# A change to a kernel

A Trainium2 kernel in Tile. Each change is traced through the code before it is run; then its result is given, and at the end why.

## The inputs

From the reference program:

~~~python
kernel_name = 'mk_gps_d4_gnn_r16_6a2144'
~~~

The reference program's inputs, by name, type and shape:

~~~text
x: float32 [3125, 256]
src: int32 [100000]
dst: int32 [100000]
edge_type_7: int32 [100000]
edge_weight: float32 [100000]
edge_weight1: float32 [100000, 1]
L0_gnn_W_src: float32 [256, 256]
L0_gnn_b_src: float32 [256]
L0_gnn_W_dst: float32 [256, 256]
L0_gnn_b_dst: float32 [256]
L0_gnn_attn: float32 [256]
L0_mix_w_qkv: float32 [256, 768]
L0_mix_b_qkv: float32 [768]
L0_mix_kln_g: float32 [32]
L0_mix_kln_b: float32 [32]
L0_mix_vln_g: float32 [32]
L0_mix_vln_b: float32 [32]
L0_mix_w1: float32 [256, 256]
L0_mix_b1: float32 [256]
L0_mix_w2: float32 [256, 256]
L0_mix_b2: float32 [256]
L0_ffn_sW1: float32 [256, 256]
L0_ffn_sb1: float32 [256]
L0_ffn_sW2: float32 [256, 128]
L0_ffn_sb2: float32 [128]
L0_ffn_sW3: float32 [128, 256]
L0_ffn_sb3: float32 [256]
L0_ffn_eW1: float32 [4, 256, 128]
L0_ffn_eb1: float32 [4, 128]
L0_ffn_eW2: float32 [4, 128, 64]
L0_ffn_eb2: float32 [4, 64]
L0_ffn_eW3: float32 [4, 64, 256]
L0_ffn_eb3: float32 [4, 256]
L0_ffn_gW: float32 [256, 4]
L0_ffn_gb: float32 [4]
L1_gnn_weights: float32 [1792, 256]
L1_mix_kln_weight: float32 [8, 1, 32]
L1_mix_kln_bias: float32 [8, 1, 32]
L1_mix_vln_weight: float32 [8, 1, 32]
L1_mix_vln_bias: float32 [8, 1, 32]
L1_ffn_Wr: float32 [256, 8]
L1_ffn_br: float32 [8]
L1_ffn_W1: float32 [8, 256, 512]
L1_ffn_b1: float32 [8, 512]
L1_ffn_W2: float32 [8, 512, 256]
L1_ffn_b2: float32 [8, 256]
L1_ffn_gamma: float32 [256]
L1_ffn_beta: float32 [256]
L2_gnn_W: float32 [256, 256]
L2_gnn_bias: float32 [256]
L2_gnn_gamma: float32 [256]
L2_gnn_beta: float32 [256]
L2_mix_Wqkv: float32 [768, 256]
L2_mix_ln1_g: float32 [256]
L2_mix_ln1_b: float32 [256]
L2_mix_W1: float32 [256, 256]
L2_mix_b1: float32 [256]
L2_mix_W2: float32 [256, 256]
L2_mix_b2: float32 [256]
L2_mix_ln2_g: float32 [256]
L2_mix_ln2_b: float32 [256]
L2_ffn_Wr: float32 [256, 8]
L2_ffn_br: float32 [8]
L2_ffn_ln_g: float32 [8, 256]
L2_ffn_ln_b: float32 [8, 256]
L2_ffn_W1: float32 [8, 256, 1024]
L2_ffn_b1: float32 [8, 1024]
L2_ffn_W2: float32 [8, 1024, 256]
L2_ffn_b2: float32 [8, 256]
L3_gnn_W: float32 [256, 256]
L3_gnn_att_src: float32 [4, 64]
L3_gnn_att_dst: float32 [4, 64]
L3_gnn_We: float32 [1, 256]
L3_gnn_att_edge: float32 [4, 64]
L3_gnn_bias: float32 [256]
L3_gnn_gamma: float32 [256]
L3_gnn_beta: float32 [256]
L3_mix_Wqkv: float32 [256, 768]
L3_mix_Wproj: float32 [256, 256]
L3_mix_bproj: float32 [256]
L3_mix_ln_g: float32 [256]
L3_mix_ln_b: float32 [256]
L3_mix_Wg1: float32 [256, 64]
L3_mix_bg1: float32 [64]
L3_mix_Wg2: float32 [64, 256]
L3_mix_bg2: float32 [256]
L3_ffn_Wr: float32 [256, 8]
L3_ffn_br: float32 [8]
L3_ffn_W1: float32 [8, 256, 256]
L3_ffn_b1: float32 [8, 256]
L3_ffn_g1: float32 [8, 256]
L3_ffn_be1: float32 [8, 256]
L3_ffn_m1: float32 [8, 256]
L3_ffn_v1: float32 [8, 256]
L3_ffn_W2: float32 [8, 256, 256]
L3_ffn_b2: float32 [8, 256]
L3_ffn_g2: float32 [8, 256]
L3_ffn_be2: float32 [8, 256]
L3_ffn_m2: float32 [8, 256]
L3_ffn_v2: float32 [8, 256]
L3_ffn_Wo: float32 [8, 256, 256]
L3_ffn_bo: float32 [8, 256]
~~~

## The kernel

This version passes the check below. Parts that the changes do not touch are left out, as marked.

~~~python
from contextlib import ExitStack
import concourse.bass as bass
import concourse.tile as tile
from concourse import mybir
from concourse._compat import with_exitstack
F32 = mybir.dt.float32
BF16 = mybir.dt.bfloat16
I32 = mybir.dt.int32
AF = mybir.ActivationFunctionType
ALU = mybir.AluOpType
AX = mybir.AxisListType
PSUM = bass.MemoryType.PSUM
DRAM = bass.MemoryType.DRAM
N = 3125
D = 256
E = 100000
BS = 125
NB = N // BS
P = 128
# ... lines 20 to 25 left out
W = NSLOT
# ... lines 27 to 63 left out
def drip(k, ins, amount):
    if k.drip is not None:
        k.drip(ins, amount)
# ... lines 67 to 94 left out
        ps = k.mm.tile([P, 512], F32, name="mm")
# ... lines 96 to 140 left out
            pk = k.agg.tile([P, 4, P], F32, name="agg")
# ... lines 142 to 155 left out
        st = nc.gpsimd.indirect_dma_start(
            out=rec_d, out_offset=bass.IndirectOffsetOnAxis(ap=pos_i[:, c:c + 1], axis=0),
            in_=recs[:, c, :], in_offset=None)
        tc.declare_no_dep(st.ins, group=key, reason="each edge has a place of its own")
# ... lines 160 to 204 left out
    nc.vector.tensor_scalar(s.off, blk, float(D), None, op0=ALU.mult)
# ... lines 206 to 217 left out
def segment_total(k, pool, s, x, H, op, out):
    nc = k.nc
    ident = 0.0 if op == "sum" else -BIG
    o0, o1 = (ALU.mult, ALU.add) if op == "sum" else (ALU.add, ALU.max)
# ... lines 222 to 276 left out
def prepare_edges(k, keep):
# ... lines 278 to 323 left out
    with k.tc.tile_pool(name="lists", bufs=1) as pool:
        for o, rec in ((d, rec_d), (s, rec_s)):
# ... lines 326 to 346 left out
            o.idx = own.tile([P, W], I32, name=o.name + "_idx")
            nc.vector.tensor_copy(o.idx, fc)
            recf = recx.bitcast(F32)
            if o is d:
                for n, i in (("ew", 2), ("ew1", 3)):
# ... lines 352 to 354 left out
            else:
# ... lines 356 to 370 left out
                for n in ("idx", "lo", "off", "w"):
# ... lines 372 to 390 left out
def load_bcast(k, pool, ap, rows, name):
    m = ap.shape[0]
    t = pool.tile([rows, m], F32, name=name)
    k.nc.sync.dma_start(t, bass.AP(tensor=ap.tensor, offset=ap.offset, ap=[[0, rows], [1, m]]))
# ... lines 395 to 403 left out
    st = pool.tile([BS, nb, 6], F32, name="ln_st")
# ... lines 405 to 413 left out
def layer_norm(k, pool, dst, src, nb=NB, eps=1e-5, g=None, b=None):
# ... lines 415 to 419 left out
    if g is not None:
        nc.vector.tensor_tensor(dst, dst, g[:, None, :].to_broadcast([BS, nb, D]), op=ALU.mult)
        nc.vector.tensor_tensor(dst, dst, b[:, None, :].to_broadcast([BS, nb, D]), op=ALU.add)
def transposed(k, dst, src, nb=NB, g=None, b=None):
    nc = k.nc
    for b0 in range(0, nb, 4):
        n = min(4, nb - b0)
        for c in range(2):
# ... lines 428 to 432 left out
            if g is None:
# ... lines 434 to 438 left out
    ps = psum(k)
# ... lines 440 to 444 left out
def mm_n(k, xt, n0, w, extra=()):
    ps = psum(k)
    C, m = w.shape[1], w.shape[2]
    pairs = [(xt[:, c, n0:n0 + BS], w[:, c, :]) for c in range(C)] + list(extra)
    for i, (a, b) in enumerate(pairs):
# ... lines 450 to 456 left out
        return k.nc.scalar.activation(out, ps, AF.Relu, bias=bias)
    return k.nc.vector.tensor_scalar(out, ps, bias, 0.0, op0=ALU.add, op1=ALU.max)
# ... lines 459 to 469 left out
def top2(k, pool, p, R, B, E):
# ... lines 471 to 474 left out
    for i in range(2):
# ... lines 476 to 487 left out
        got.append((o, v))
    return got
def combine(k, pool, got, w1, w2, R, B, E):
    nc = k.nc
    (o1, _), (o2, _) = got
    w = pool.tile([R, B, E], F32, name="gate_w")
    nc.vector.tensor_tensor(w, o1, bc(w1[:, :, None], [R, B, E]), op=ALU.mult)
# ... lines 495 to 508 left out
    ps = psum(k)
# ... lines 510 to 517 left out
def gate_t(k, w, E):
    wt = k.big.tile([E, N], F32, name="gate_t", tag="A")
# ... lines 520 to 537 left out
def gather(k, out, table, idx):
    k.nc.gpsimd.indirect_dma_start(out=out, out_offset=None, in_=table,
                                   in_offset=bass.IndirectOffsetOnAxis(ap=idx, axis=0))
def aggregate(k, gp, s, table, w, acc):
# ... lines 542 to 544 left out
    for g in range(s.ng):
        ps = k.agg.tile([P, 512], F32, name="agg")
        for j in range(GS):
            sl = g * GS + j
            G = gp.tile([P, D], F32, name="rows", bufs=6)
            gather(k, G, table, s.idx[:, sl:sl + 1])
            S = gp.tile([P, BS], F32, name="hot", bufs=4)
            nc.vector.tensor_scalar(S, k.iota[:, :BS], s.lo[:, sl:sl + 1], w[:, sl:sl + 1],
                                    op0=ALU.is_equal, op1=ALU.mult)
            nc.tensor.matmul(ps[:BS, :D], S, G, start=j == 0, stop=j == GS - 1)
# ... lines 555 to 560 left out
def accumulate(k, s, g, acc, ps, before):
    nc = k.nc
    d = acc[:, bass.ds(block_offset(k, nc.vector, s, g, before), D)]
    before.append(nc.vector.tensor_tensor(d, d, ps, op=ALU.add))
def rows_out(k, dram, b, tile_ap):
    k.nc.sync.dma_start(dram[b * BS:(b + 1) * BS, :], tile_ap)
def layer0(k):
    nc, tc, I = k.nc, k.tc, k.ins
    d = k.d
    with tc.tile_pool(name="l0g", bufs=1) as gp:
        a = gp.tile([P, W], F32, name="edge_a")
        xn, xt = k.fresh_norm(gp)
        el_d = k.dpool.tile([N, D], F32, name="el_d")
        er = k.big.tile([BS, NB * D], F32, name="A")
        with tc.tile_pool(name="l0e", bufs=1) as ep:
            wsd = ep.tile([P, 2, 512], F32, name="wsd")
            bsd = ep.tile([1, 512], F32, name="bsd")
            for i, n in enumerate(("src", "dst")):
# ... lines 579 to 583 left out
            for b in range(NB):
# ... lines 585 to 587 left out
                rows_out(k, el_d, b, el)
                nc.vector.tensor_copy(er[:, b * D:(b + 1) * D], ps[:, D:])
            attention0(k, gp, ep, el_d, er, attn, a)
        acc = k.big.tile([BS, NB * D], F32, name="A")
        with tc.tile_pool(name="l0m", bufs=1) as mp:
            aggregate(k, gp, d, el_d, a, acc)
# ... lines 594 to 596 left out
def attention0(k, gp, ep, el_d, er, attn, a):
# ... lines 598 to 601 left out
    for g in range(d.ng):
        r = block_offset(k, nc.tensor, d, g, prods)
        for j in range(GS):
            sl = g * GS + j
            G = gp.tile([P, D], F32, name="rows", bufs=6)
            gather(k, G, el_d, d.idx[:, sl:sl + 1])
            S = gp.tile([P, BS], F32, name="hot", bufs=4)
            nc.vector.tensor_scalar(S, k.iota[:, :BS], d.lo[:, sl:sl + 1], None,
                                    op0=ALU.is_equal)
            pt = k.tp.tile([P, 512], F32, name="tp")
            nc.tensor.transpose(pt[:BS, :P], S, k.ident)
            ST = ep.tile([BS, P], F32, name="hot_t", bufs=2)
            nc.scalar.copy(ST, pt[:BS, :P])
            pe = k.agg.tile([P, 512], F32, name="agg")
            mm = nc.tensor.matmul(pe[:, :D], ST, er[:, bass.ds(r, D)], start=True, stop=True)
            t = ep.tile([P, D], F32, name="msg", bufs=2)
            nc.vector.tensor_tensor(t, pe[:, :D], G, op=ALU.add)
# ... lines 619 to 622 left out
        prods.append(mm)
# ... lines 624 to 642 left out
def kv_blocks(k, mp, pkv, mask, scale):
    out = []
    for m in range(2):
        t = mp.tile([P, P], F32, name=f"bd{m}")
        k.nc.vector.scalar_tensor_tensor(t, pkv[m][:, :P], scale, mask, op0=ALU.mult,
                                         op1=ALU.mult)
        out.append(t)
    return out
def mix0(k, mp, xn, xt):
# ... lines 652 to 655 left out
    for c in range(2):
        rows = wqkv[c * P:(c + 1) * P, :]
        for t, dst in ((0, wq[:, c, :]), (1, wkv[:, c, :D]), (2, wkv[:, c, D:])):
            nc.sync.dma_start(dst.rearrange("p (h d) -> p h d", d=32), head_view(rows, t))
# ... lines 660 to 665 left out
        ps = psum(k)
# ... lines 667 to 670 left out
    for i, n in enumerate(("kln_g", "vln_g", "kln_b", "vln_b")):
# ... lines 672 to 680 left out
    for b0 in range(0, NB, 2):
        n = min(2, NB - b0)
        G = n * 16
# ... lines 684 to 690 left out
        center_heads(k, mp, v, m[:, :G], G)
        r = mp.tile([BS, 32], F32, name="kv_r", bufs=2)
        var_heads(k, mp, v, r[:, :G], G)
        nc.vector.tensor_scalar(r[:, :G], r[:, :G], 1.0 / 32, 1e-5, op0=ALU.mult, op1=ALU.add)
        nc.scalar.activation(r[:, :G], r[:, :G], AF.Sqrt)
        nc.vector.reciprocal(r[:, :G], r[:, :G])
        nc.vector.tensor_tensor(v, v, bc(r[:, :G, None], [BS, G, 32]), op=ALU.mult)
# ... lines 698 to 706 left out
    for n0, nn in NT:
# ... lines 708 to 710 left out
        for m in range(2):
            drip(k, nc.scalar.activation(q[:, m, :nn], mm_t(k, wq, m * P, P, xt, n0, nn),
                                         AF.Identity, bias=bq[:, m:m + 1]), 2.0)
        for m in range(2):
            ps = psum(k)
            nc.tensor.matmul(ps[:, :nn], bd[m], q[:, m, :nn], start=True, stop=True)
            drip(k, nc.vector.tensor_tensor(ret[:, m, :nn], ps[:, :nn], xt[:, m, n0:n0 + nn],
                                            op=ALU.add), 1.0)
        for f in range(2):
            drip(k, nc.scalar.activation(h[:, f, :nn], mm_t(k, w1, f * P, P, ret, 0, nn), AF.Gelu,
                                         bias=b1[:, f:f + 1]), 2.0)
        for j in range(nn // BS):
            b = n0 // BS + j
            ps = mm_n(k, h, j * BS, w2, [bias_row(k, b2)])
            drip(k, add_to_x(k, mp, b, ps, None if xn is None else xn[:, b, :]), 2.0)
def add_to_x(k, mp, b, ps, other):
    nc = k.nc
    r = nc.vector.tensor_tensor(k.x[:, b, :], k.x[:, b, :], ps, op=ALU.add)
    if other is not None:
        nc.vector.tensor_tensor(k.x[:, b, :], k.x[:, b, :], other, op=ALU.add)
    return r
def center_heads(k, mp, v, m, G):
# ... lines 733 to 735 left out
    nc.vector.tensor_tensor(v, v, bc(m[:, :, None], [BS, G, 32]), op=ALU.subtract)
def var_heads(k, mp, v, r, G):
    sq = mp.tile([BS, 32, 32], F32, name="kv_sq", bufs=2)
    k.nc.scalar.activation(sq[:, :G, :], v, AF.Square)
    k.nc.vector.tensor_reduce(r, sq[:, :G, :], AX.X, ALU.add)
def ffn0(k):
    nc, tc, I = k.nc, k.tc, k.ins
    E = 4
    with tc.tile_pool(name="f0", bufs=1) as fp:
# ... lines 745 to 769 left out
        for n0, nn in NT:
            h1 = fp.tile([P, 2, 500], F32, name="h1", bufs=2)
            h2 = fp.tile([P, 1, 500], F32, name="h2", bufs=2)
            for f in range(2):
                drip(k, relu(k, h1[:, f, :nn], mm_t(k, sw1, f * P, P, xt, n0, nn),
                             sb1[:, f:f + 1]), 2.0)
            drip(k, relu(k, h2[:, 0, :nn], mm_t(k, sw2, 0, P, h1, 0, nn), sb2[:, 0:1]), 2.0)
            g2 = fp.tile([64, E, 500], F32, name="g2", bufs=2)
            for e in range(E):
                g1 = fp.tile([P, 1, 500], F32, name="g1", bufs=2)
                drip(k, relu(k, g1[:, 0, :nn], mm_t(k, ew1[e], 0, P, xt, n0, nn),
                             eb1[:, e:e + 1]), 2.0)
                drip(k, relu(k, g2[:, e, :nn], mm_t(k, ew2[e], 0, 64, g1, 0, nn),
                             eb2[:, e:e + 1]), 1.0)
            for j in range(nn // BS):
                b = n0 // BS + j
# ... lines 786 to 798 stand in the diff
    T = 7
    with tc.tile_pool(name="l1g", bufs=1) as gp:
        for n in ("idx", "lo", "off", "w"):
            setattr(s, n, fetch(k, gp, s, n))
# ... lines 803 to 820 left out
        acc = k.big.tile([BS, NB * D], F32, name="A")
# ... lines 822 to 826 left out
def mix1(k, mp, xn, xt):
# ... lines 828 to 832 left out
    for b0 in range(0, NB, 2):
        n = min(2, NB - b0)
        G = n * 8
# ... lines 836 to 839 left out
        nc.vector.tensor_reduce(m[:, :G], xv, AX.X, ALU.add)
        nc.vector.tensor_scalar(m[:, :G], m[:, :G], 1.0 / 32, None, op0=ALU.mult)
        nc.vector.tensor_tensor(v, xv, bc(m[:, :G, None], [BS, G, 32]), op=ALU.subtract)
        r = mp.tile([BS, 32], F32, name="kv_r", bufs=2)
        var_heads(k, mp, v, r[:, :G], G)
        nc.vector.tensor_scalar(r[:, :G], r[:, :G], 1.0 / 31, None, op0=ALU.mult)
        nc.scalar.activation(r[:, :G], r[:, :G], AF.Sqrt)
        nc.vector.tensor_scalar(r[:, :G], r[:, :G], 1e-5, None, op0=ALU.add)
        nc.vector.reciprocal(r[:, :G], r[:, :G])
        nc.vector.tensor_tensor(v, v, bc(r[:, :G, None], [BS, G, 32]), op=ALU.mult)
        kv = mp.tile([BS, 2, 2, D], F32, name="kv", bufs=2)
        for i, t in enumerate("kv"):
# ... lines 852 to 863 left out
        ps = psum(k)
# ... lines 865 to 868 left out
def ffn1(k):
    nc, tc, I = k.nc, k.tc, k.ins
    E, F, FT = 8, 512, 4
    cap = -(-N * 5 // (4 * E))
    with tc.tile_pool(name="f1", bufs=1) as fp:
# ... lines 874 to 881 left out
        ps = psum(k)
# ... lines 883 to 901 left out
        for i in range(2):
# ... lines 903 to 906 left out
            rows = fp.tile([P, 1 + 2 + FT], F32, name="rowsf")
            nc.vector.tensor_copy(rows[:, 0:1], ex)
            for c in range(2 + FT):
                size, off = (D, c) if c < 2 else (F, c - 2)
                nc.vector.tensor_scalar(rows[:, 1 + c:2 + c], ex, float(size), float(off * P),
                                        op0=ALU.mult, op1=ALU.add)
                nc.vector.tensor_tensor(rows[:, 1 + c:2 + c], rows[:, 1 + c:2 + c], k.part,
                                        op=ALU.add)
            ri = fp.tile([P, 1 + 2 + FT], I32, name=f"rowsi{i}")
            nc.vector.tensor_copy(ri, rows)
            a = fp.tile([P, 2, F], F32, name=f"w1_{i}")
            for c in range(2):
                gather(k, a[:, c, :], w1r, ri[:, 1 + c:2 + c])
            b = fp.tile([P, FT, D], F32, name=f"w2_{i}")
            b1t = fp.tile([P, FT], F32, name=f"b1_{i}")
            for c in range(FT):
                gather(k, b[:, c, :], w2r, ri[:, 3 + c:4 + c])
                gather(k, b1t[:, c:c + 1], b1r, ri[:, 3 + c:4 + c])
            b2t = fp.tile([P, D], F32, name="b2t")
            gather(k, b2t, I["L1_ffn_b2"], ri[:, 0:1])
# ... lines 927 to 931 left out
            w1.append(a)
            w2.append(b)
            b1.append(b1t)
# ... lines 935 to 951 left out
def layer2(k):
    nc, tc, I = k.nc, k.tc, k.ins
    d = k.d
    with tc.tile_pool(name="l2g", bufs=1) as gp:
# ... lines 956 to 961 left out
        with tc.tile_pool(name="l2e", bufs=1) as ep:
            ew = fetch(k, ep, d, "ew")
            to_col(k, ewc, ew)
            tot = ep.tile([P, 1, W], F32, name="edge_t")
            segment_total(k, ep, d, ew[:, None, :], 1, "sum", tot)
            deg_d = k.dpool.tile([P * W, 1], F32, name="deg_d")
            nc.sync.dma_start(deg_d.rearrange("(p f) o -> p (f o)", p=P), tot[:, 0, :])
            for b in range(NB):
                gather(k, deg[:, b:b + 1], deg_d, d.selfpos[:, b:b + 1])
# ... lines 971 to 978 left out
        h_d = k.dpool.tile([N, D], F32, name="h_d")
        for b in range(NB):
            ps = mm_n(k, xt, b * BS, w)
            h = gp.tile([BS, D], F32, name="hrow", bufs=3)
            nc.scalar.activation(h, ps, AF.Copy, scale=dinv[:, b:b + 1])
            rows_out(k, h_d, b, h)
        acc = k.big.tile([BS, NB * D], F32, name="A")
        with tc.tile_pool(name="l2m", bufs=1) as mp:
            aggregate(k, gp, d, h_d, ewc, acc)
            mix2(k, mp, xn, xt)
        av = acc.rearrange("p (b d) -> p b d", d=D)
        for b in range(NB):
            nc.vector.scalar_tensor_tensor(av[:, b, :], av[:, b, :], dinv[:, b:b + 1],
                                           xn[:, b, :], op0=ALU.mult, op1=ALU.add)
        nc.vector.tensor_tensor(av, av, bc(bias[:, None, :], [BS, NB, D]), op=ALU.add)
        layer_norm(k, gp, av, av, NB, 1e-5, gam, bet)
        nc.vector.tensor_tensor(k.x, k.x, av, op=ALU.add)
# ... lines 996 to 1000 left out
    nc.vector.tensor_scalar(t, ps, 0.0, None, op0=ALU.min)
    nc.scalar.activation(t, t, AF.Exp)
    nc.vector.scalar_tensor_tensor(out, ps, 0.0, t, op0=ALU.max, op1=ALU.add)
def mix2(k, mp, xn, xt):
# ... lines 1005 to 1008 left out
    for dst, ap in ((wqkv, I["L2_mix_Wqkv"]), (w1, I["L2_mix_W1"]), (w2, I["L2_mix_W2"])):
        for o0 in range(0, ap.shape[0], D):
            raw = mp.tile([P, 2, D], F32, name="raw")
            nc.sync.dma_start(raw, ap[o0:o0 + D, :].rearrange("(a p) c -> p a c", p=P))
            for c in range(2):
# ... lines 1014 to 1017 left out
                evac(k, dst[:, c, o0:o0 + D], pt[:, :D])
# ... lines 1019 to 1025 left out
        ps = mm_n(k, xt, b * BS, wqkv[:, :, D:])
# ... lines 1027 to 1035 left out
    for m in range(2):
# ... lines 1037 to 1040 left out
        bd.append(t)
    for n0, nn in NT:
# ... lines 1043 to 1072 left out
        xb = k.x[:, b0:b0 + nb, :]
        nc.vector.tensor_tensor(xb, xb, x1[:, :nb, :], op=ALU.add)
# ... lines 1075 to 1128 left out
def ffn2(k):
# ... lines 1130 to 1140 left out
    with tc.tile_pool(name="f2", bufs=1) as fp:
# ... lines 1142 to 1189 left out
        with tc.tile_pool(name="f2w", bufs=2) as wp:
            before = []
            for g in range(NG2):
# ... lines 1193 to 1199 left out
                before.append(nc.sync.dma_start(w2, w2r[:, bass.ds(r, 2), :, :]))
# ... lines 1201 to 1224 left out
        with tc.tile_pool(name="f2y", bufs=6) as yp:
            for b in range(NB):
                for a, v in enumerate((v1, v2)):
                    yr = yp.tile([BS, D], F32, name="yr")
                    gather(k, yr, ys_d, pos[:, a * NB + b:a * NB + b + 1])
                    nc.vector.scalar_tensor_tensor(k.x[:, b, :], yr, v[:, b:b + 1], k.x[:, b, :],
                                                   op0=ALU.mult, op1=ALU.add)
def layer3(k):
# ... lines 1233 to 1235 left out
    with tc.tile_pool(name="l3g", bufs=1) as gp:
# ... lines 1237 to 1242 left out
        xp_d = k.dpool.tile([N, D], F32, name="xp_d")
        with tc.tile_pool(name="l3e", bufs=1) as ep:
            attention3(k, gp, ep, w, xt, xp_d, al)
        acc = k.big.tile([BS, NB * D], F32, name="A")
        with tc.tile_pool(name="l3m", bufs=1) as mp:
            nc.vector.memset(acc, 0.0)
            adds = []
            for g in range(d.ng):
                ps = k.agg.tile([P, 512], F32, name="agg")
                for j in range(GS):
                    sl = g * GS + j
                    G = gp.tile([P, D], F32, name="rows", bufs=6)
                    gather(k, G, xp_d, d.idx[:, sl:sl + 1])
                    S = gp.tile([P, BS], F32, name="hot", bufs=4)
# ... lines 1257 to 1265 left out
        av = acc.rearrange("p (b d) -> p b d", d=D)
        nc.vector.tensor_tensor(av, av, bc(bias[:, None, :], [BS, NB, D]), op=ALU.add)
        layer_norm(k, gp, av, av, NB, 1e-5, gam, bet)
        nc.vector.tensor_tensor(av, av, xn, op=ALU.add)
        nc.vector.scalar_tensor_tensor(k.x, av, 0.0, k.x, op0=ALU.max, op1=ALU.add)
    ffn3(k)
def attention3(k, gp, ep, w, xt, xp_d, al):
# ... lines 1273 to 1275 left out
    rows = {n: load_bcast(k, ep, I["L3_gnn_" + n].rearrange("a b -> (a b)"), P, n)
# ... lines 1277 to 1290 left out
        ps = mm_n(k, xt, b * BS, w)
# ... lines 1292 to 1299 left out
        st = nc.gpsimd.indirect_dma_start(
            out=ad_d, out_offset=bass.IndirectOffsetOnAxis(ap=d.selfpos[:, b:b + 1], axis=0),
            in_=a_d[:, b, :], in_offset=None)
        tc.declare_no_dep(st.ins, group="scatter_a", reason="each node has a place of its own")
# ... lines 1304 to 1319 left out
    for sl in range(d.ng * GS):
        gather(k, col[:, sl, :], as_d, d.idx[:, sl:sl + 1])
    L = k.big.tile([P, H, W], F32, name="A")
# ... lines 1323 to 1344 left out
def mix3(k, mp, xn, xt):
# ... lines 1346 to 1359 left out
    for i, (n0, nn) in enumerate(NT):
# ... lines 1361 to 1384 left out
    for m in range(2):
# ... lines 1386 to 1389 left out
        bd.append(t)
    for n0, nn in NT:
# ... lines 1392 to 1409 left out
        for j in range(nb):
            ps = mm_n(k, gt, j * BS, wp, [bias_row(k, bp)])
            xb = k.x[:, b0 + j, :]
            nc.vector.tensor_tensor(xb, xb, ps, op=ALU.add)
def ffn3(k):
    nc, tc, I = k.nc, k.tc, k.ins
    E = 8
    with tc.tile_pool(name="f3", bufs=1) as fp:
# ... lines 1418 to 1421 left out
        st = []
        for i in "12":
# ... lines 1424 to 1436 left out
            st.append((c["g"], c["b"]))
# ... lines 1438 to 1441 left out
        for e in range(E):
            ws = []
            for n in ("W1", "W2", "Wo"):
                t = fp.tile([P, 2, D], F32, name="w_" + n, bufs=2)
                nc.sync.dma_start(t, I["L3_ffn_" + n][e].rearrange("(c p) m -> p c m", p=P))
                ws.append(t)
            for n0, nn in NT:
                a, a0 = xt, n0
                for i in range(2):
                    h = fp.tile([P, 2, 500], F32, name=f"h{i}", bufs=2)
                    for f in range(2):
                        nc.scalar.activation(h[:, f, :nn], mm_t(k, ws[i], f * P, P, a, a0, nn),
                                             AF.Relu, scale=st[i][0][:, e, f:f + 1],
                                             bias=st[i][1][:, e, f:f + 1])
                    a, a0 = h, 0
                for j in range(nn // BS):
                    b = n0 // BS + j
                    xb = k.x[:, b, :]
                    if e == 0:
                        pb = psum(k)[:BS, :D]
                        nc.tensor.matmul(pb, wt[:, b * BS:(b + 1) * BS], bo, start=True, stop=True)
                        nc.vector.tensor_tensor(xb, xb, pb, op=ALU.add)
                    ps = mm_n(k, a, j * BS, ws[2])
                    nc.vector.scalar_tensor_tensor(xb, ps, w[:, b, e:e + 1], xb, op0=ALU.mult,
                                                   op1=ALU.add)
                    if e == E - 1:
                        nc.sync.dma_start(k.out[b * BS:(b + 1) * BS, :], xb)
NS = NB
OV = 12
SL = NS + OV
# ... lines 1472 to 1476 left out
GQ = 4
# ... lines 1478 to 1506 left out
def fixed_places(k, pool):
# ... lines 1508 to 1575 left out
    ov = t_("ov")
    nc.vector.tensor_scalar(ov, rank, 32.5, None, op0=ALU.is_gt)
    To = t_("To", 1)
    nc.vector.scalar_tensor_tensor(junk, ov, 1.0, last, op0=ALU.mult, op1=ALU.mult, accum_out=To)
    caro = carries(k, pool, To, whole, 1)
    orank = t_("orank")
    nc.vector.tensor_tensor_scan(orank, m, ov, caro, op0=ALU.mult, op1=ALU.add)
    nc.vector.tensor_tensor(orank, orank, rank, op=ALU.subtract)
    nc.vector.tensor_tensor(orank, orank, ov, op=ALU.mult)
# ... lines 1585 to 1597 left out
    nc.vector.tensor_scalar(slot, shi, -1.0, float(NS), op0=ALU.mult, op1=ALU.add)
    nc.vector.tensor_tensor(slot, slot, ov, op=ALU.mult)
# ... lines 1600 to 1605 left out
    nc.vector.scalar_tensor_tensor(code, shi, float(P), slo, op0=ALU.mult, op1=ALU.add)
# ... lines 1607 to 1609 left out
    nc.vector.scalar_tensor_tensor(code, code, float(P), lo, op0=ALU.mult, op1=ALU.add)
# ... lines 1611 to 1614 left out
    for j in range(NB):
        nc.vector.scalar_tensor_tensor(junk, shi, float(j), ov, op0=ALU.is_equal, op1=ALU.mult,
                                       accum_out=V[:, 28 + j:29 + j])
    ps = psum(k)
# ... lines 1619 to 1635 left out
def place(k, keep):
    nc, tc = k.nc, k.tc
    e = k.e = Ctx()
    e.ew = keep.tile([P, NB, SL], F32, name="e_ew")
# ... lines 1640 to 1646 left out
    with tc.tile_pool(name="place", bufs=1) as pool:
# ... lines 1648 to 1651 left out
        for i in range(NB):
# ... lines 1653 to 1657 left out
            loads.append(nc.sync.dma_start(
# ... lines 1659 to 1673 left out
            for w, t in enumerate((code, e.ew, e.ew1)):
                nc.scalar.copy(t[:, i, :], ps[:, w * SL:(w + 1) * SL])
    with tc.tile_pool(name="decode", bufs=1) as pool:
# ... lines 1677 to 1691 left out
        e.idx = keep.tile([P, NB, SL], I32, name="e_idx")
        nc.vector.scalar_tensor_tensor(y, sh, float(BS), sl, op0=ALU.mult, op1=ALU.add)
        nc.vector.tensor_copy(e.idx, y)
# ... lines 1695 to 1717 left out
def hot_rows(k, pool, dram, i, s0, n, dt, name, bufs):
    raw = pool.tile([P, GQ * P], BF16, name=name + "_r", bufs=bufs)
    bcast_rows(k, raw[:, :n * P], dram, i, s0, n)
    t = pool.tile([P, GQ * P], dt, name=name, bufs=bufs)
# ... lines 1722 to 1734 left out
    return t
def quarter_reduce(k, pool, x, H, op, out):
    nc = k.nc
    t = pool.tile([P, H, 32], F32, name="qr_t", bufs=2)
# ... lines 1739 to 1744 stand in the diff
    nc.scalar.copy(parts[0], t)
    r = pool.tile(list(t.shape), F32, name="sr_r", bufs=3)
    nc.vector.tensor_tensor(r, t, parts[0], op=ALU.subtract)
    nc.scalar.copy(parts[1], r)
    nc.vector.tensor_tensor(parts[2], r, parts[1], op=ALU.subtract)
def tables0(k, xt, el3):
    nc, I = k.nc, k.ins
    el_d = k.dpool.tile([N, ZW], F32, name="el_d")
    er3_d = k.dpool.tile([N, 3 * ZW], BF16, name="er3_d")
    er_d = k.dpool.tile([N, D], F32, name="er_d")
    with k.tc.tile_pool(name="l0t", bufs=1) as ep:
# ... lines 1756 to 1766 left out
        for b in range(NB):
# ... lines 1768 to 1770 left out
            rows_out(k, el_d, b, t)
# ... lines 1772 to 1782 left out
    return el_d, er3_d, er_d
def fast_layer0(k):
# ... lines 1785 to 1788 left out
    elab = k.big.tile([BS, NB, 2, ZW], BF16, name="A")
    raw = k.big.tile([P, NB * D], F32, name="xn")
    elc = raw.bitcast(BF16)[:BS, :NB * ZW].rearrange("p (b z) -> p b z", z=ZW)
    zo_a = raw[:, NB * ZW // 2:NB * ZW // 2 + OV * ZW].rearrange("p (o z) -> p o z", z=ZW)
    el3 = (elab[:, :, 0, :], elab[:, :, 1, :], elc)
    el_d, er3_d, er_d = tables0(k, xt, el3)
    with tc.tile_pool(name="l0s", bufs=1) as sp:
        k.drip = scatter_overflow(k, sp)
# ... lines 1797 to 1803 stand in the diff
        k.drip = None
def sum_edges0(k, xt, el3, el_d, er3_d, er_d, zo_a):
    nc, tc, I, e = k.nc, k.tc, k.ins, k.e
    with tc.tile_pool(name="l0e", bufs=1) as ep:
# ... lines 1808 to 1813 left out
        zo_b = ep.tile([P, OV, ZW], F32, name="zo_b")
        e.dlb = ep.tile([P, NB, SL], BF16, name="dlb")
        nc.vector.tensor_copy(e.dlb, e.dl)
        st = {}
        def begin(i):
            b = st[i] = Ctx()
            b.er3 = ep.tile([BS, 3, ZW], BF16, name="er3", bufs=2)
            nc.sync.dma_start(b.er3.rearrange("p t z -> p (t z)"), er3_d[i * BS:(i + 1) * BS, :])
            b.er = ep.tile([BS, D], F32, name="er", bufs=2)
# ... lines 1823 to 1833 stand in the diff
            nc.vector.tensor_scalar(t[:, :n * P], t[:, :n * P], k.part, None, op0=ALU.is_equal)
            return t
        def score(b, s, z):
            jk = ep.tile([P, ZW], BF16, name="jk")
            nc.vector.scalar_tensor_tensor(jk, z, 0.0, at, op0=ALU.max, op1=ALU.mult,
                                           accum_out=b.score[:, s:s + 1])
        def overflow(i):
            b = st[i]
            for o0 in range(0, OV, LQ):
                n = min(LQ, OV - o0)
                DT = hot(e.dlT_d, i, NS + o0, n, "hotd")
                for u in range(n):
# ... lines 1846 to 1849 left out
                    zo = b.zo[:, o0 + u, :]
                    nc.vector.tensor_tensor(zo, z, zo, op=ALU.add)
                    score(b, NS + o0 + u, zo)
            nc.vector.memset(b.zo[:, :, D:D + 1], 1.0)
        def scores(i, g):
            b, s0 = st[i], g * LQ
            DT = hot(e.dlT_d, i, s0, LQ, "hotd")
            ST = hot(e.slT_d, i, s0, LQ, "hots")
            zt = b.z[g] = ep.tile([P, LQ, ZW], F32, name="z", bufs=8)
            nc.vector.memset(zt[:, :, D:D + 1], 1.0)
            for u in range(LQ):
# ... lines 1861 to 1868 left out
                drip(k, nc.scalar.copy(zt[:, u, :D], z[:, :D]), 1.0)
                score(b, s, z)
        def soft(i):
# ... lines 1872 to 1892 left out
            b.agg = k.agg.tile([P, 512], F32, name="agg")[:BS, :D + 1]
        def sums(i, s0, n, rows):
            b = st[i]
            hd = dst_hot(k, ep, i, s0, n)
            for u in range(n):
                s = s0 + u
                pd = ep.tile([P, P], F32, name="whot", bufs=5)
# ... lines 1900 to 1905 stand in the diff
            nc.vector.tensor_scalar(rec[:, 0:1], b.agg[:, D:], -1.0, None, op0=ALU.mult)
            nc.vector.tensor_scalar(rec[:, 1:2], b.agg[:, D:], 1e-30, None, op0=ALU.max)
            nc.vector.reciprocal(rec[:, 1:2], rec[:, 1:2])
            nc.vector.scalar_tensor_tensor(b.er, b.er, rec[:, 0:1], b.agg[:, :D], op0=ALU.mult,
                                           op1=ALU.add)
            nc.vector.scalar_tensor_tensor(k.x[:, i, :], b.er, rec[:, 1:2], k.x[:, i, :],
# ... lines 1912 to 1917 stand in the diff
                if g == 0:
                    begin(i)
                if g == NG - 1:
                    overflow(i)
# ... lines 1922 to 1940 stand in the diff
                              bc(k.iotab[:, None, :], [P, n, P]), op=ALU.is_equal)
    return t
def node_sums(k, pool, i):
    nc, e = k.nc, k.e
    c = Ctx()
    def begin():
        c.ab = pool.tile([P, SL, 7], BF16, name="ns_ab", bufs=2)
        split3(k, pool, e.ew[:, i, :], c.ab[:, :, 0:3], [P, SL], "ns_a")
        split3(k, pool, e.ew1[:, i, :], c.ab[:, :, 3:6], [P, SL], "ns_b")
        nc.vector.memset(c.ab[:, :, 6:7], 1.0)
        c.ps = psum(k)
    def add(s0):
        n = min(LQ, SL - s0)
        hd = dst_hot(k, pool, i, s0, n)
        for u in range(n):
            nc.tensor.matmul(c.ps[:7, :BS], c.ab[:, s0 + u, :], hd[:, u, :BS], start=s0 + u == 0,
# ... lines 1957 to 1965 left out
    return [begin] + [lambda s0=s0: add(s0) for s0 in range(0, SL, LQ)] + [end]
def hot_src(k, pool, e, i, s0, n):
    nc = k.nc
    S = pool.tile([P, GQ, P], F32, name="hotsrc", bufs=2)
    nc.vector.tensor_tensor(S[:, :n, :], bc(e.sl[:, i, s0:s0 + n, None], [P, n, P]),
                            bc(k.iota[:, None, :], [P, n, P]), op=ALU.is_equal)
    return S
def weighted_hot(k, pool, e, i, s, w):
    t = pool.tile([P, P], F32, name="whot", bufs=5)
    if w is None:
# ... lines 1976 to 1979 left out
def overflow_places(k, keep):
    nc, e = k.nc, k.e
    C = NB * OV
# ... lines 1983 to 1986 left out
    with k.tc.tile_pool(name="l1o", bufs=1) as op:
# ... lines 1988 to 1994 left out
        rec = lrec.rearrange("p (i o) w -> p i o w", o=OV)
# ... lines 1996 to 2000 left out
        nc.vector.tensor_copy(shf.rearrange("p (i o) -> p i o", o=OV), e.sh[:, :, NB:])
# ... lines 2002 to 2007 left out
        ps = psum(k)
# ... lines 2009 to 2030 left out
def scatter_overflow(k, pool):
    nc, tc, e = k.nc, k.tc, k.e
    C = NB * OV
    d = Ctx()
    d.c, d.sum, d.every = 0, 0.0, 1.0
    def step(ins):
        c = d.c
        i, o = divmod(c, OV)
        d.c += 1
        if o == 0:
            d.lpos = pool.tile([P, OV], I32, name="lpos", bufs=2)
            nc.sync.dma_start(d.lpos, e.lpos_d[:, c:c + OV])
            d.lrec = pool.tile([P, OV, 4], F32, name="lrec", bufs=2)
            nc.sync.dma_start(d.lrec, e.lrec_d[:, c:c + OV, :])
        st = nc.gpsimd.indirect_dma_start(
            out=e.lov_d, out_offset=bass.IndirectOffsetOnAxis(ap=d.lpos[:, o:o + 1], axis=0),
            in_=d.lrec[:, o, :], in_offset=None)
        tc.declare_no_dep(st.ins, group="scatter_l", reason="each edge has a place of its own")
        tc.add_to_no_dep_group("scatter_l", st.ins)
        if ins is not None:
            tc.add_manual_dep(st.ins, ins.ins.name, mybir.DependencyInfo(
                mybir.DependencyClass.Sync, mybir.DependencyReason.DATA), reason="spread")
    def more(ins, amount):
        d.sum += amount
        while d.sum >= d.every and d.c < C:
            d.sum -= d.every
# ... lines 2057 to 2060 left out
    more.state, more.rest = d, rest
# ... lines 2062 to 2087 left out
LG = 5
def weights1(k, pool, o, j, w):
    nc = k.nc
    c = Ctx()
    def count(s0):
        n = min(LG, L1S - s0)
        if s0 == 0:
# ... lines 2095 to 2097 left out
            c.cnt = k.agg.tile([P, 512], F32, name="agg")[:7, :BS]
        S = pool.tile([P, LG, P], BF16, name="l_hot", bufs=3)
        nc.vector.tensor_tensor(S[:, :n, :], bc(o.slb[:, j, s0:s0 + n, None], [P, n, P]),
                                bc(k.iotab[:, None, :], [P, n, P]), op=ALU.is_equal)
        for u in range(n):
            nc.tensor.matmul(c.cnt, c.oh[:, s0 + u, :], S[:, u, :BS], start=s0 + u == 0,
# ... lines 2104 to 2137 left out
def fast_layer1(k):
    nc, tc, I = k.nc, k.tc, k.ins
    T = 7
    with tc.tile_pool(name="l1g", bufs=1) as gp:
# ... lines 2142 to 2160 left out
        with tc.tile_pool(name="l1m", bufs=1) as mp:
            k.e.dlb = gp.tile([P, NB, SL], BF16, name="dlb")
            nc.vector.tensor_copy(k.e.dlb, k.e.dl)
# ... lines 2164 to 2171 left out
            for j in range(NB):
                steps = side(j + 1)
                agg = k.agg.tile([P, 512], F32, name="agg")[:BS, :D]
                for s in range(L1S):
                    G = gp.tile([P, D], F32, name="rows", bufs=16)
                    gather(k, G, y_d, o.yidx[:, j, s:s + 1])
                    S = gp.tile([P, P], F32, name="hot", bufs=10)
                    nc.vector.tensor_scalar(S, k.iota, o.sl[:, j, s:s + 1], ws[j][:, s:s + 1],
                                            op0=ALU.is_equal, op1=ALU.mult)
                    nc.tensor.matmul(agg, S[:, :BS], G, start=s == 0, stop=s == L1S - 1)
                    n = len(steps) * (s + 1) // L1S - len(steps) * s // L1S
                    for f in steps[len(steps) * s // L1S:len(steps) * s // L1S + n]:
                        f()
# ... lines 2185 to 2224 stand in the diff
        w = load_w(k, gp, I["L2_gnn_W"], "w")
        deg = gp.tile([BS, NB], F32, name="deg")
        nc.vector.tensor_scalar(deg, e.nd[:BS, :, 0], 1.0, None, op0=ALU.add)
        dinv = gp.tile([BS, NB], F32, name="dinv")
# ... lines 2229 to 2235 left out
        h_d = k.dpool.tile([N, D], F32, name="h_d")
        av = k.big.tile([BS, NB, D], F32, name="A")
        for b in range(NB):
            ps = mm_n(k, xt, b * BS, w)
            nc.scalar.activation(av[:, b, :], ps, AF.Copy, scale=dinv[:, b:b + 1])
            rows_out(k, h_d, b, av[:, b, :])
        res_d = k.dpool.tile([N, D], F32, name="res2_d")
        with tc.tile_pool(name="l2m", bufs=1) as mp:
# ... lines 2244 to 2251 stand in the diff
        bias = load_bcast(k, gp, I["L2_gnn_bias"], BS, "bias")
        gam = load_bcast(k, gp, I["L2_gnn_gamma"], BS, "gam")
        bet = load_bcast(k, gp, I["L2_gnn_beta"], BS, "bet")
        for b in range(NB):
            nc.vector.scalar_tensor_tensor(av[:, b, :], av[:, b, :], dinv[:, b:b + 1],
                                           xn[:, b, :], op0=ALU.mult, op1=ALU.add)
        nc.vector.tensor_tensor(av, av, bc(bias[:, None, :], [BS, NB, D]), op=ALU.add)
        layer_norm(k, gp, av, av, NB, 1e-5, gam, bet)
        nc.vector.tensor_tensor(k.x, k.x, av, op=ALU.add)
# ... lines 2261 to 2268 left out
XW = D + 4
def tables3(k, gp, xt, xp3, a_s, a_d, kh):
    nc, I = k.nc, k.ins
    H, C = 4, 64
    xp_d = k.dpool.tile([N, XW], F32, name="xp_d")
    with k.tc.tile_pool(name="l3t", bufs=1) as pp:
        w = load_w(k, pp, I["L3_gnn_W"], "w")
        rows = {n: load_bcast(k, pp, I["L3_gnn_" + n].rearrange("a b -> (a b)"), P, n)
                for n in ("att_src", "att_dst", "We", "att_edge")}
        nc.vector.tensor_tensor(rows["We"], rows["We"], rows["att_edge"], op=ALU.mult)
        nc.vector.tensor_reduce(kh, rows["We"].rearrange("p (h c) -> p h c", c=C), AX.X, ALU.add)
        for b in range(NB):
            xp = pp.tile([BS, XW], F32, name="xp", bufs=3)
            nc.scalar.copy(xp[:, :D], mm_n(k, xt, b * BS, w))
            for n, a in (("att_src", a_s), ("att_dst", a_d)):
                t = pp.tile([BS, D], F32, name="att", bufs=2)
                nc.vector.tensor_tensor(t, xp[:, :D], rows[n][:BS], op=ALU.mult)
# ... lines 2286 to 2288 left out
            rows_out(k, xp_d, b, xp)
            split_rows(k, pp, xp, [t[:, b, :] for t in xp3])
    return xp_d
def fast_layer3(k):
# ... lines 2293 to 2295 left out
    res_d = k.dpool.tile([N, D], F32, name="res_d")
    with tc.tile_pool(name="l3g", bufs=1) as gp:
# ... lines 2298 to 2300 left out
        xpab = k.big.tile([BS, NB, 2, XW], BF16, name="A")
# ... lines 2302 to 2309 left out
        xp_d = tables3(k, gp, xt, xp3, a_s, a_d, kh)
        with tc.tile_pool(name="l3e", bufs=1) as ep:
# ... lines 2312 to 2323 left out
            ndl = e.ew
            nc.vector.tensor_scalar(ndl, e.dl, -1.0, None, op0=ALU.mult)
            dt_b = ep.tile([P, SL * P], BF16, name="dt_b")
            ovr = k.big.tile([P, 2, OV, XW], F32, name="xt")
            st = {}
# ... lines 2329 to 2343 stand in the diff
                bcast_rows(k, ST, e.slT_d, i, s0, LQ)
                nc.vector.tensor_scalar(ST, ST, k.part, None, op0=ALU.is_equal)
                zt = b.z[g] = ep.tile([P, LQ, XW], F32, name="z", bufs=8)
                for u in range(LQ):
# ... lines 2348 to 2358 left out
            def logits(i):
# ... lines 2360 to 2363 left out
                for g in range(NS // LQ):
                    o = L[:, g * LQ:(g + 1) * LQ, :]
                    nc.vector.tensor_tensor(o, o, b.z[g][:, :, D:], op=ALU.add)
                nc.vector.tensor_tensor(L[:, NS:, :], L[:, NS:, :], b.ov[:, :, D:], op=ALU.add)
# ... lines 2368 to 2383 left out
            def weights(i):
# ... lines 2385 to 2396 left out
                b.agg = k.agg.tile([P, 512], F32, name="agg")[:BS, :XW]
            def sums(i, s0, n, rows):
                b = st[i]
                near = ep.tile([P, LQ, P], BF16, name="near", bufs=2)
                for u in range(n):
                    nc.scalar.activation(near[:, u, :], k.iota, AF.Abs,
                                         bias=ndl[:, i, s0 + u:s0 + u + 1])
                hd = ep.tile([P, LQ, P], F32, name="whot", bufs=3)
                nc.scalar.activation(hd[:, :n, :], near[:, :n, :], AF.Relu, bias=k.ones[:, 0:1],
                                     scale=-1.0)
                rv = rows[:, :, :D].rearrange("p u (h c) -> p u h c", c=C)
                nc.vector.tensor_tensor(rv, rv, bc(b.L[:, s0:s0 + n, :, None], [P, n, H, C]),
                                        op=ALU.mult)
                nc.vector.tensor_copy(rows[:, :, D:], b.L[:, s0:s0 + n, :])
                for u in range(n):
# ... lines 2412 to 2417 stand in the diff
                r = ep.tile([BS, D], F32, name="res", bufs=2)
                rv = r.rearrange("p (h c) -> p h c", c=C)
                nc.vector.tensor_tensor(rv, b.xp.rearrange("p (h c) -> p h c", c=C),
                                        bc(sp[:, :, None], [BS, H, C]), op=ALU.mult)
                nc.vector.tensor_tensor(r, r, b.agg[:, :D], op=ALU.add)
                nc.vector.scalar_tensor_tensor(sp, b.agg[:, D:], 1e-16, sp, op0=ALU.add,
                                               op1=ALU.add)
                nc.vector.reciprocal(sp, sp)
                nc.vector.tensor_tensor(rv, rv, bc(sp[:, :, None], [BS, H, C]), op=ALU.mult)
# ... lines 2427 to 2432 stand in the diff
                    if g == 0:
                        begin(i)
# ... lines 2435 to 2441 stand in the diff
                if t >= 0:
# ... lines 2443 to 2455 stand in the diff
        xn = k.big.tile([BS, NB, D], F32, name="xn")
        nc.sync.dma_start(xn, xn_d.rearrange("(b p) d -> p b d", p=BS))
        av = k.big.tile([BS, NB, D], F32, name="A")
        nc.sync.dma_start(av, res_d.rearrange("(b p) d -> p b d", p=BS))
# ... lines 2460 to 2463 left out
        nc.vector.tensor_tensor(av, av, bc(bias[:, None, :], [BS, NB, D]), op=ALU.add)
        layer_norm(k, gp, av, av, NB, 1e-5, gam, bet)
        nc.vector.tensor_tensor(av, av, xn, op=ALU.add)
        nc.vector.scalar_tensor_tensor(k.x, av, 0.0, k.x, op0=ALU.max, op1=ALU.add)
    ffn3(k)
@with_exitstack
def gnn_stack(ctx: ExitStack, tc: tile.TileContext, ins, out, layers=4):
    k = Ctx()
    k.tc, k.nc, k.ins, k.out, k.turn, k.drip = tc, tc.nc, ins, out, False, None
# ... lines 2473 to 2487 left out
        fixed_places(k, st.enter_context(tc.tile_pool(name="fixed", bufs=1)))
# ... lines 2489 to 2500 left out
def pools(k, st, tag):
    def pool(name, **kw):
        return st.enter_context(k.tc.tile_pool(name=name + tag, **kw))
# ... lines 2504 to 2506 left out
    k.agg = pool("agg", bufs=2, space=PSUM)
    k.keep = pool("keep", bufs=1)
def start_x(k, st):
    nc = k.nc
    k.big = st.enter_context(k.tc.tile_pool(name="big", bufs=1))
# ... lines 2512 to 2543 left out
~~~

## The check

Each version is built for the chip and then run in the instruction-level simulator with its race detector on. The run must end, and the outputs must be finite and agree with the reference within bounds. A version can fail by a data race, a semaphore race, a deadlock, NaN or inf, wrong values, a read of memory that it has not written, or a refusal by the build. The simulator fills memory that was never written with NaN and refuses most reads of bytes that still belong to an earlier tile. Tile gives a tile its slot at its first write; tiles of one tag take their slots in the order in which the code first writes them, while other ready work may be reordered; a deadlock over slots is found when the kernel is built.

## Change 1, to the kernel above

~~~diff
--- before.py
+++ after.py
@@ -786,13 +786,15 @@
                 ps = mm_n(k, h2, j * BS, sw3, [bias_row(k, sb3),
                                                (wt[:, n0 + j * BS:n0 + (j + 1) * BS], eb3)])
                 xb = k.x[:, b, :]
-                drip(k, nc.vector.tensor_tensor(xb, xb, ps, op=ALU.add), 4.0)
+                drip(k, nc.vector.tensor_tensor(xb, xb, ps, op=ALU.add), 2.0)
                 for e in range(E):
                     pe = psum(k)[:BS, :D]
                     nc.tensor.matmul(pe, g2[:, e, j * BS:(j + 1) * BS], ew3[:, e, :], start=True,
                                      stop=True)
-                    nc.vector.scalar_tensor_tensor(xb, pe, w[:, b, e:e + 1], xb, op0=ALU.mult,
-                                                   op1=ALU.add)
+                    r = nc.vector.scalar_tensor_tensor(xb, pe, w[:, b, e:e + 1], xb, op0=ALU.mult,
+                                                       op1=ALU.add)
+                    if e == 1:
+                        drip(k, r, 2.0)
 def layer1(k):
     nc, tc, I = k.nc, k.tc, k.ins
     s = k.s
@@ -1739,6 +1741,7 @@
     nc.vector.transpose(t.rearrange("p h d -> p (h d)"), x.rearrange("p h d -> p (h d)"))
     nc.vector.tensor_reduce(out, t, AX.X, op)
 LQ = 5
+OG = [(g * OV // 5, (g + 1) * OV // 5) for g in range(5)]
 ZW = D + 2
 def split_rows(k, pool, t, parts):
     nc = k.nc
@@ -1797,7 +1800,7 @@
         k.drip.state.every = NS / 6
         sum_edges0(k, xt, el3, el_d, er3_d, er_d, zo_a)
         with tc.tile_pool(name="l0m", bufs=1) as mp:
-            k.drip.state.every = 1.7
+            k.drip.state.every = 2.2
             mix0(k, mp, None, xt)
         ffn0(k)
         k.drip.rest()
@@ -1823,11 +1826,11 @@
             nc.sync.dma_start(b.er, er_d[i * BS:(i + 1) * BS, :])
             b.score = ep.tile([P, SL], F32, name="score", bufs=2)
             b.z = {}
-        def gathers(i):
-            b = st[i]
             b.zo = zo_b if i % 2 else zo_a
-            for o in range(OV):
-                gather(k, b.zo[:, o, :], el_d, e.idx[:, i, NS + o:NS + o + 1])
+        def gathers(i, o0, o1):
+            for o in range(o0, o1):
+                gather(k, (zo_b if i % 2 else zo_a)[:, o, :], el_d,
+                       e.idx[:, i, NS + o:NS + o + 1])
         def hot(dram, i, s0, n, name):
             t = ep.tile([P, LQ * P], BF16, name=name, bufs=2)
             bcast_rows(k, t[:, :n * P], dram, i, s0, n)
@@ -1900,6 +1903,11 @@
                 nc.scalar.activation(pd, hd[:, u, :], AF.Copy, scale=b.p[:, s:s + 1])
                 nc.tensor.matmul(b.agg, pd[:, :BS], rows[:, u, :D + 1], start=s == 0,
                                  stop=s == SL - 1)
+        def overflow_sums(i, g):
+            o0, o1 = OG[g]
+            sums(i, NS + o0, o1 - o0, st[i].zo[:, o0:o1, :])
+            if i + 2 < NB:
+                gathers(i + 2, o0, o1)
         def finish(i):
             b = st[i]
             rec = ep.tile([BS, 2], F32, name="rec", bufs=2)
@@ -1912,6 +1920,8 @@
                                            op0=ALU.mult, op1=ALU.add)
         NG = NS // LQ
         LAG = 3
+        for i in range(2):
+            gathers(i, 0, OV)
         for t in range(NB * NG + NG + LAG):
             i, g = divmod(t, NG)
             if i < NB:
@@ -1922,19 +1932,14 @@
                 scores(i, g)
                 if g == NG - 1:
                     soft(i)
-            start = i if g == LAG - 2 and i < NB else None
             t -= NG + LAG - 1
             if t >= 0:
                 i, g = divmod(t, NG)
                 if i < NB:
                     sums(i, g * LQ, LQ, st[i].z[g])
+                    overflow_sums(i, g)
                     if g == NG - 1:
-                        for o0 in range(0, OV, LQ):
-                            n = min(LQ, OV - o0)
-                            sums(i, NS + o0, n, st[i].zo[:, o0:o0 + n, :])
                         finish(i)
-            if start is not None:
-                gathers(start)
 def dst_hot(k, pool, i, s0, n):
     t = pool.tile([P, LQ, P], BF16, name="dsthot", bufs=3)
     k.nc.vector.tensor_tensor(t[:, :n, :], bc(k.e.dlb[:, i, s0:s0 + n, None], [P, n, P]),
@@ -2185,40 +2190,46 @@
                 nc.vector.tensor_tensor(k.x[:, j, :], k.x[:, j, :], agg, op=ALU.add)
             mix1(k, mp, xn, xt)
     ffn1(k)
-def dense_sums(k, ep, i, h_d, hv, res_d, dlb):
+def dense_sums(k, ep, i, h_d, hv, res_d, dlb, rows):
     nc, e = k.nc, k.e
     def hots(s0, n):
         hd = ep.tile([P, GQ, P], BF16, name="dsthot", bufs=2)
         nc.vector.tensor_tensor(hd[:, :n, :], bc(dlb[:, i, s0:s0 + n, None], [P, n, P]),
                                 bc(k.iotab[:, None, :], [P, n, P]), op=ALU.is_equal)
-        out = []
+        pd = ep.tile([P, GQ, P], F32, name="whot", bufs=2)
         for u in range(n):
-            pd = ep.tile([P, P], F32, name="whot", bufs=4)
-            nc.scalar.activation(pd, hd[:, u, :], AF.Copy, scale=e.ew[:, i, s0 + u:s0 + u + 1])
-            out.append(pd)
-        return out
+            nc.scalar.activation(pd[:, u, :], hd[:, u, :], AF.Copy,
+                                 scale=e.ew[:, i, s0 + u:s0 + u + 1])
+        return pd
     agg = k.agg.tile([P, 512], F32, name="agg")[:BS, :D]
-    rows = []
-    for o in range(OV):
-        G = ep.tile([P, D], F32, name="rows", bufs=OV)
-        gather(k, G, h_d, e.idx[:, i, NS + o:NS + o + 1])
-        rows.append(G)
-    for s0 in range(0, NS, GQ):
+    for g, s0 in enumerate(range(0, NS, GQ)):
         n = min(GQ, NS - s0)
         S = hot_src(k, ep, e, i, s0, n)
         pa = psum(k)
-        for u, pd in enumerate(hots(s0, n)):
-            nc.tensor.matmul(pa[:, u * P:(u + 1) * P], S[:, u, :], pd, start=True, stop=True)
+        pd = hots(s0, n)
+        for u in range(n):
+            nc.tensor.matmul(pa[:, u * P:(u + 1) * P], S[:, u, :], pd[:, u, :], start=True,
+                             stop=True)
         A = ep.tile([P, GQ, P], F32, name="dense", bufs=2)
         evac(k, A[:, :n, :], pa[:, :n * P].rearrange("p (u d) -> p u d", d=P))
+        if g:
+            o0 = 2 * (g - 1)
+            pd = hots(NS + o0, 2)
+            for o in range(o0, o0 + 2):
+                nc.tensor.matmul(agg, pd[:, o - o0, :BS], rows[i * OV + o], start=False, stop=False)
+                overflow_row(k, ep, rows, h_d, i * OV + o + OR)
         for u in range(n):
-            nc.tensor.matmul(agg, A[:BS, u, :BS], hv[:, s0 + u, :], start=s0 + u == 0, stop=False)
-    for o0 in range(0, OV, GQ):
-        for u, pd in enumerate(hots(NS + o0, GQ)):
-            nc.tensor.matmul(agg, pd[:, :BS], rows[o0 + u], start=False, stop=o0 + u == OV - 1)
+            nc.tensor.matmul(agg, A[:BS, u, :BS], hv[:, s0 + u, :], start=s0 + u == 0,
+                             stop=s0 + u == NS - 1)
     r = ep.tile([BS, D], F32, name="res")
     nc.vector.tensor_tensor(r, hv[:, i, :], agg, op=ALU.add)
     rows_out(k, res_d, i, r)
+OR = 10
+def overflow_row(k, ep, rows, h_d, n):
+    i, o = divmod(n, OV)
+    if i < NB:
+        G = rows[n] = ep.tile([P, D], F32, name="rows", bufs=OR)
+        gather(k, G, h_d, k.e.idx[:, i, NS + o:NS + o + 1])
 def fast_layer2(k):
     nc, tc, I, e = k.nc, k.tc, k.ins, k.e
     with tc.tile_pool(name="l2g", bufs=1) as gp:
@@ -2244,8 +2255,11 @@
             with tc.tile_pool(name="l2e", bufs=1) as ep:
                 dlb = ep.tile([P, NB, SL], BF16, name="dlb")
                 nc.vector.tensor_copy(dlb, e.dl)
+                rows = {}
+                for n in range(OR):
+                    overflow_row(k, ep, rows, h_d, n)
                 for i in range(NB):
-                    dense_sums(k, ep, i, h_d, av, res_d, dlb)
+                    dense_sums(k, ep, i, h_d, av, res_d, dlb, rows)
                 mix2(k, mp, xn, xt)
         av = k.big.tile([BS, NB, D], F32, name="A")
         nc.sync.dma_start(av, res_d.rearrange("(b p) d -> p b d", p=BS))
@@ -2329,15 +2343,15 @@
             def begin(i):
                 b = st[i] = Ctx()
                 b.z = {}
+                b.ov = ovr[:, i % 2]
                 b.DT = dt_b if i % 2 else dt_a
                 bcast_rows(k, b.DT, e.dlT_d, i, 0, SL)
                 nc.vector.tensor_scalar(b.DT, b.DT, k.part, None, op0=ALU.is_equal)
                 b.xp = ep.tile([BS, D], F32, name="xprow", bufs=2)
                 nc.sync.dma_start(b.xp, xp_d[i * BS:(i + 1) * BS, :D])
-            def gathers(i):
-                st[i].ov = ovr[:, i % 2]
-                for o in range(OV):
-                    gather(k, st[i].ov[:, o, :], xp_d, e.idx[:, i, NS + o:NS + o + 1])
+            def gathers(i, o0, o1):
+                for o in range(o0, o1):
+                    gather(k, ovr[:, i % 2, o, :], xp_d, e.idx[:, i, NS + o:NS + o + 1])
             def select(i, g):
                 b, s0 = st[i], g * LQ
                 ST = ep.tile([P, LQ * P], BF16, name="hots", bufs=2)
@@ -2412,6 +2426,11 @@
                     s = s0 + u
                     nc.tensor.matmul(b.agg, hd[:, u, :BS], rows[:, u, :], start=s == 0,
                                      stop=s == SL - 1)
+            def overflow_sums(i, g):
+                o0, o1 = OG[g]
+                sums(i, NS + o0, o1 - o0, st[i].ov[:, o0:o1, :])
+                if i + 2 < NB:
+                    gathers(i + 2, o0, o1)
             def finish(i):
                 b = st[i]
                 sp = b.sp
@@ -2427,6 +2446,8 @@
                 rows_out(k, res_d, i, r)
             NG = NS // LQ
             LAG = 3
+            for i in range(2):
+                gathers(i, 0, OV)
             for t in range(NB * NG + NG + LAG):
                 i, g = divmod(t, NG)
                 if i < NB:
@@ -2435,7 +2456,6 @@
                     select(i, g)
                     if g == NG - 1:
                         logits(i)
-                start = i if g == LAG - 2 and i < NB else None
                 if g == LAG - 2 and 0 < i <= NB:
                     weights(i - 1)
                 t -= NG + LAG - 1
@@ -2443,13 +2463,9 @@
                     i, g = divmod(t, NG)
                     if i < NB:
                         sums(i, g * LQ, LQ, st[i].z[g])
+                        overflow_sums(i, g)
                         if g == NG - 1:
-                            for o0 in range(0, OV, LQ):
-                                n = min(LQ, OV - o0)
-                                sums(i, NS + o0, n, st[i].ov[:, o0:o0 + n, :])
                             finish(i)
-                if start is not None:
-                    gathers(start)
         bias = load_bcast(k, gp, I["L3_gnn_bias"], BS, "bias")
         gam = load_bcast(k, gp, I["L3_gnn_gamma"], BS, "gam")
         bet = load_bcast(k, gp, I["L3_gnn_beta"], BS, "bet")
~~~

### Trace

**Step 1. Hunks in order.**
- ffn0: the drip on the first add into `xb` falls from 4.0 to 2.0. A second drip of 2.0 hangs on the `scalar_tensor_tensor` of `e == 1`.
- Module: new `OG`, built from `OV`.
- fast_layer0: `every` for mix0 goes from 1.7 to 2.2.
- sum_edges0: `begin` sets `b.zo`; `gathers` takes a range; new `overflow_sums`; gathers for blocks 0 and 1 go ahead of the loop; the tail loop and `start` go. Buffers `zo_a`, `zo_b`, the agg bank, tags dsthot and whot.
- dense_sums: whot becomes [P, GQ, P] with 2 slots; overflow matmuls move inside the group loop; tag rows has `OR` = 10 slots, fed by `overflow_row`.
- fast_layer2: a `rows` dict and ten gathers ahead of the loop.
- fast_layer3: the sum_edges0 scheme over again, on `ovr`.

**Step 2. Drips.** Does a changed rate lose a scatter? `while d.sum >= d.every and d.c < C` bounds the count, and `k.drip.rest()` still follows `ffn0(k)`. The body of `rest` is left out, but it is unchanged and does not depend on the rate. Every new `ins` precedes the scatter that depends on it in code order, so the manual edge points backward and makes no cycle. `r` is the value of a VectorE call; other VectorE calls are passed to `drip` the same way, which then reads `ins.ins.name`. That `scalar_tensor_tensor` returns an instruction too is not printed; a builder that did otherwise for this one call would be odd.

**Step 3. OG.** OV = 12 gives bounds 0, 2, 4, 7, 9, 12, so the ranges are (0,2), (2,4), (4,7), (7,9), (9,12). All twelve places are covered once, and the widths 2, 2, 3, 2, 3 fit the LQ = 5 tiles. `OV` stands above this line in the module.

**Step 4. Layer 0 accumulation order.** NS = 25, NG = 5, SL = 37. Block i, g = 0: `sums` runs s = 0..4, with `start=s == 0` on the first, then s = 25, 26. g = 2: s = 10..14, then 29..31. g = 4: s = 20..24, then 34..36, and `stop=s == SL - 1` falls on 36, the last issued. Is there a second start in the bank while the group is open? Each block has one s = 0 and its own `k.agg` tile. PSUM page: only the first matmul clears the bits, the rest add. TensorE completes matmuls in program order, and Tile makes `finish(i)` wait for them, so the sum is whole when it is read.

**Step 5. Life of zo in layer 0.** In trips: `overflow(i)` at t = 5i+4, `soft(i)` in the same trip, `sums(i, g)` at t = 5i+7+g.
- Block 0: gathered ahead of the loop, overflow at t = 4, slices consumed at t = 7..11.
- Block 2 shares `zo_a`: its slices are gathered at t = 7..11, each after the matmuls of the same slice, and `overflow(2)` runs at t = 14.
- Middle block 12: refilled at t = 57..61 in the steps of block 10, overflow at t = 64.
- Block 24: refilled in block 22's steps at t = 117..121, overflow at t = 124. Blocks 23 and 24 fail `i + 2 < NB` and gather nothing.

Could a gather hit rows that `overflow` has yet to change? `overflow(i)`, with its memset of column D over the whole buffer, precedes every sum of i; the next memset on that buffer is at 5i+14, after the last refill at 5i+11. The refill brings el_d's own value into column D, and that memset replaces it before the matmul reads it. The write after the PE read, on the same tile, is an overlap that Tile orders; nothing here opts those gathers out of tracking. The scatters' no-dep group covers `e.lov_d` only.

**Step 6. The early gathers in layer 0.** `el_d` is complete in code order once `tables0` returns, and Tile follows DRAM tiles. `zo_a` is raw columns 3225..6320 of 6400, while `elc` occupies columns 0..3224, so they are disjoint. `begin(i)` at t = 5i sets `b.zo` before `overflow(i)` uses it, and `gathers` no longer needs `st[i]`, which does not exist for the future block.

**Step 7. Layer 2 group loop.** s0 = 0, 4, ..., 24 gives g = 0..6. At g = 0 only the dense part is added; s = 0 starts agg. At g = 1, o0 = 0; at g = 6, o0 = 10, so o covers 0..11. The last group has n = 1: overflow 10 and 11 come first, then s = 24 with `stop=s0 + u == NS - 1`. Start is first and stop is last. The four `pa` matmuls start in a different bank, on disjoint columns, none accumulating, so their bit clears harm nothing.

`pd` is rebound by the overflow `hots`; does a pa matmul take the new one? The pa matmuls have been issued by then. Unwritten planes of whot (n = 1, or 2) are not read: the loops run over `range(n)` and over the pair. Operands `pd[:, o - o0, :BS]` [128,125] and a row tile [128,256] are both SBUF F32, going into agg [125,256].

**Step 8. Slots of rows.** Ten tiles, n = 0..9, are filled ahead. Block 0, o = 0 reads `rows[0]`, then n = 10 takes a slot; the matmul that frees it precedes it in code and does not depend on it. o = 11 reads rows[11], made at o = 1. Block 1, o = 0 reads rows[12], made in block 0 at o = 2. Block 24: o = 1 makes rows[299]; o = 2 asks for 300, where divmod gives i = 25, refused by `if i < NB`. No read lacks its gather and no wait cycle arises. whot, two slots: the first is consumed by the pa matmuls, the second by the agg matmuls, before the next group's pair; the agg matmuls need only rows gathered earlier. `OR` sits below `dense_sums`, but is looked up at call time.

Space per partition: whot 2 × 2048 against 4 × 512, plus 2048; rows 10 × 1024 against 12 × 1024, minus 2048. Net zero.

**Step 9. Layer 3.** `logits(i)` at 5i+4 reads `b.ov[:, :, D:]`, `weights(i)` runs at 5i+6, sums at 5i+7+g. `sums` scales its rows in place, one slice once, then multiplies, then `gathers(i + 2, o0, o1)` refills that slice. logits(i+2) at 5i+14 follows the last refill at 5i+11. Does `finish` read `b.ov`? Its printed lines use b.sp, b.xp and b.agg. The left-out parts of `logits` and `weights` run before the sums.

`ovr` takes the slot of tag xt earlier now. Does anyone read xt between the new gathers and the old place, end of trip 1? Those trips hold only `begin` and `select`, whose printed lines name no xt. `xp_d` is full width from `rows_out(k, xp_d, b, xp)`.

**Step 10. Weighing.** No fault was found. The riskiest new access is the refill of a zo or ovr slice in the midst of the previous owner's sums; it is closed by `gathers(i + 2, o0, o1)` standing after `sums(...)` on the same slice, with overflow and logits three trips after the last refill. What remains is unseen code and the scheduler's slot order. The forecast is a pass.

Verdict before the run: it passes the check (chance of passing: 88 in 100).

### Result

The version passed the check. It also gave the right result on a Trainium2 chip.

## Why change 1 passed

A near version read memory that it had not written, or went out of bounds:

~~~text
RuntimeError: Attempt to read data for psum tensor agg_34406 (id: 1917) accessed memory that's potentially conflicting with
  - agg_31882 (line 2179, id: 1722)
~~~

From that version to this one:

~~~diff
--- before.py
+++ after.py
@@ -2217,8 +2217,8 @@
             pd = hots(NS + o0, 2)
             for o in range(o0, o0 + 2):
-                nc.tensor.matmul(agg, pd[:, o - o0, :BS], rows[i * OV + o], start=o == 0, stop=False)
+                nc.tensor.matmul(agg, pd[:, o - o0, :BS], rows[i * OV + o], start=False, stop=False)
                 overflow_row(k, ep, rows, h_d, i * OV + o + OR)
         for u in range(n):
-            nc.tensor.matmul(agg, A[:BS, u, :BS], hv[:, s0 + u, :], start=False,
+            nc.tensor.matmul(agg, A[:BS, u, :BS], hv[:, s0 + u, :], start=s0 + u == 0,
                              stop=s0 + u == NS - 1)
     r = ep.tile([BS, D], F32, name="res")
~~~

The place most easily broken is the accumulation in `dense_sums`, where overflow terms now stand inside the dense groups.

With `NS` = 25 and `GQ` = 4, group g = 0 issues only the dense matmuls s = 0..3. `if g` holds the first overflow pair back to g = 1. So s = 0 is the first write to each block's new `agg` tile, and `start=s0 + u == 0` marks it. The twelve overflow matmuls carry `start=False`. The last dense one, s = 24, comes after overflow 10 and 11 and carries the stop.

The near version put the flag on `start=o == 0`. Its first matmul, s = 0, then added into a bank never restarted for the new tile. An accumulating write reads the bank, which still held the earlier `agg_31882`; the message reports that read.

The PSUM page gives the rule: the first matmul issued must clear the bits, and one without the flag adds where old bits are set. A start at o = 0 in g = 1 would also clear the bits and overwrite the four dense terms already there, so they would be lost from the sum. By that page a chip would give wrong sums without an error; not run.

The trace in hindsight. The forecast was right. Step 7 decided it: it ran g = 0..6, put s = 24 last and found that "At g = 0 only the dense part is added; s = 0 starts agg", the very flag on which the near version differs. Step 10 named the zo and ovr refill as riskiest; the near run shows only the start flag breaking.

Recounted: the bounds of `OG`, the trips 5i+4, 5i+11 and 5i+14, the last row 299, and whot plus rows at net zero bytes.

Step 2 rested on the left-out body of `rest` and a guess about the value `scalar_tensor_tensor` returns; the pass shows that the value did no harm, but does not prove the guess, since `if ins is not None` would let a `None` through. Step 9 rested partly on left-out lines of `select`, `logits` and `weights`; the pass and the correct chip run show no harm there.

To carry over. When matmuls are interleaved into an open PSUM accumulation group, follow issue order from the first trip, with its guards, and check that the start flag sits on the matmul issued first in that group and, while the group is open, on no later one in the same bank and quadrants.
